# A change to a kernel

A Trainium2 kernel in raw Bass. Each change is traced through the code before it is run; then its result is given, and at the end why.

## The inputs

From the reference program:

~~~python
kernel_name = 'mk_lm_tower_d1_tok_ids768_r4_3e7bb3'
~~~

The reference program's inputs, by name, type and shape:

~~~text
x: int32 [64, 128]
fside_BSS_adj_cooc: float32 [64, 128, 128]
itok_BS_1_30519: int32 [64, 128]
fside_BSS_adj_het: float32 [64, 128, 128]
itok_BS_0_30521: int32 [64, 128]
fside_BSS_adj_isg: float32 [64, 128, 128]
itok_BS_1_30520: int32 [64, 128]
L0_tok_word_emb: float32 [30522, 192]
L0_tok_pos_emb: float32 [128, 192]
L0_tok_W_cooc: float32 [16, 192]
L0_tok_b_cooc: float32 [16]
L0_tok_W_het: float32 [16, 192]
L0_tok_b_het: float32 [16]
L0_tok_W_isg: float32 [16, 192]
L0_tok_b_isg: float32 [16]
L0_tok_W_proj: float32 [192, 240]
L0_tok_b_proj: float32 [192]
L0_tok_ln_gamma: float32 [192]
L0_tok_ln_beta: float32 [192]
L0_attn_w1: float32 [16, 3]
L0_attn_b1: float32 [16]
L0_attn_w2: float32 [16, 16]
L0_attn_b2: float32 [16]
L0_attn_w3: float32 [192, 16]
L0_attn_b3: float32 [192]
L0_attn_freq: float32 [16]
L0_attn_deltas_abs: float32 [192]
L0_attn_bias: float32 [192]
L0_ffn_Wr: float32 [8, 192]
L0_ffn_Wi: float32 [8, 768, 192]
L0_ffn_bi: float32 [8, 768]
L0_ffn_Wo: float32 [8, 192, 768]
L0_ffn_bo: float32 [8, 192]
~~~

## The kernel

This version passes the check below. Parts that the changes do not touch are left out, as marked.

~~~python
from contextlib import ExitStack
import concourse.bass as bass
from concourse import mybir
B, S, D = 64, 128, 192
V = 30522
GRAPHS, GD = 3, 16
E, F = 8, 768
D0 = 128
D1 = D - D0
PG = D1 + GRAPHS * GD
Q = 4
NQ = B // Q
FC = F // 128
WI, WO = 2 * F, FC * D
WE = WI + WO
UP, DOWN = WI + FC, WO + D
BLOB = UP + DOWN
XROW = 2 * D + 4
TS = 256
NT = (2 * B * S + E * (TS - 1)) // TS
NC = NT * TS // 128
CC = 8
UNITS = D // CC
CHUNKS = UNITS // 2
RING = 6
KG = GRAPHS * Q
QG = 4
GRP = QG * Q
NG = NQ // QG
XR = D // D1
HC = D // 2
HALF = B // 2
PAIRS = HALF // 2
NA = NQ // 2
TA = 25
PC0 = (0, 2 * TA)
PCN = (2 * TA, NC - 2 * TA)
W3 = 2
WK = 3
WB = 2
FIRST = 3
AHEAD = 5
RX = 6
RY = 3
TG = 16
TBS = (HALF // TG, B // TG)
FAR = 65536.0
ID_0 = float((127 + 7 - B) * S)
NFFT = 2 * S
EPS_TOK, EPS_LN = 1e-12, 1e-5
TWO_PI = 6.283185307179586
C1 = 6.28125
C2 = 0.0019350051879882812
C3 = TWO_PI - C1 - C2
MAGIC = 12582912.0
SPARE = 2 * TS
LATE = 8
def tower(nc, t, out):
    fp32, bf16, i32, u32 = mybir.dt.float32, mybir.dt.bfloat16, mybir.dt.int32, mybir.dt.uint32
    ALU, ACT, AX = mybir.AluOpType, mybir.ActivationFunctionType, mybir.AxisListType
    ctx = ExitStack()
    with ctx:
        def sb(name, shape, dt=fp32):
            return ctx.enter_context(nc.sbuf_tensor(name, shape, dt))
        def sem(name):
            return ctx.enter_context(nc.semaphore(name))
        def repeat(ap, at, n):
            dims = [list(d) for d in ap.ap]
            dims.insert(at, [0, n])
            return bass.AP(tensor=ap.tensor, offset=ap.offset, ap=dims)
        def reverse(ap):
            dims = [list(d) for d in ap.ap]
            step, n = dims[-1]
            dims[-1] = [-step, n]
            return bass.AP(tensor=ap.tensor, offset=ap.offset + step * (n - 1), ap=dims)
        def after(eng, semaphore, value):
            if not isinstance(value, int) or value > 0:
                eng.wait_ge(semaphore, value)
        out_rows = out[0:B * S, :].rearrange("(b s) d -> b s d", s=S)
        kpad_d = nc.dram_tensor("kpad_d", (D, NFFT), fp32).ap()
        xtab_d = nc.dram_tensor("xtab_d", (B * S, XROW // 2), fp32).ap()
        blob_d = nc.dram_tensor("blob_d", (E, 128, BLOB), fp32).ap()
        def parts(room):
            up_w, down_w = room[:, 0:UP], room[:, UP:BLOB]
            return (up_w[:, 0:WI // 2].bitcast(bf16), up_w[:, WI // 2:WI].bitcast(bf16), up_w[:, WI:UP],
                    down_w[:, 0:WO // 2].bitcast(bf16), down_w[:, WO // 2:WO].bitcast(bf16), down_w[:, WO:DOWN])
# ... lines 87 to 96 left out
        pick_b = sb("pick_b", [128, Q])
        ids_i = sb("ids_i", [128, 1 + GRAPHS, B], i32)
        wp0 = sb("wp0", [128, D])
        wp1 = sb("wp1", [PG, D])
        posb = sb("posb", [128, D])
        scale_shift = sb("scale_shift", [128, 2 * D])
        gamma, beta = scale_shift[:, 0:D], scale_shift[:, D:2 * D]
        wg = sb("wg", [128, 2, GRAPHS, 128])
        gbias = sb("gbias", [128, 1])
        wr = sb("wr", [128, XR, 128])
# ... lines 107 to 113 left out
        emb_g = sb("emb_g", [128, 2, Q, D])
        ev_g = sb("ev_g", [128, 2, GRAPHS, Q, D])
        adj_s = sb("adj_s", [128, 2, GRAPHS, Q, 128])
        gt_s = sb("gt_s", [128, 2, KG])
        gsum = [ev_g[:, p, 0, 0:GRAPHS, :].rearrange("p b d -> p (b d)") for p in range(2)]
        xt0 = sb("xt0", [128, 2, Q * 128])
        xt1 = sb("xt1", [128, 2, Q * 128])
# ... lines 121 to 134 left out
        PART = HALF * XROW // 2
        U_room = sb("U", [128, 2 * PART])
        Ut = [U_room[:, x * PART:x * PART + D * HALF].rearrange("p (c b) -> p c b", b=HALF) for x in range(2)]
        xrow_f = [U_room[:, x * PART:(x + 1) * PART].rearrange("p (b x) -> p b x", b=HALF) for x in range(2)]
        wst = sb("wst", [128, WE])
        blob = sb("blob", [128, BLOB])
        raw_w = [wst[:, :], U_room[:, PART:PART + WE]]
        split_w = [blob[:, :], U_room[:, PART + WE:PART + WE + BLOB]]
        old_adj = adj_s[:, :, :, :, :].rearrange("p a j q h -> p (a j q h)")
        old_ev = ev_g[:, :, :, :, :].rearrange("p a g q d -> p (a g q d)")
# ... lines 145 to 147 left out
        UNIT = CC * 128
# ... lines 149 to 157 left out
        def hot_room(room, x, at, width):
            n = TBS[x] * width
            return room[:, at:at + 2 * n].bitcast(bf16).rearrange("p (a m n i) -> p a m n i", a=2, m=TBS[x], i=2)
# ... lines 161 to 179 left out
        def of_part(room, x):
            return room[:, E * HALF * x:E * HALF * (x + 1)].rearrange("p (e b) -> p e b", e=E)
# ... lines 182 to 199 left out
        late = sb("late", [1, LATE], i32)
        wbuf = [U_room[:, w * BLOB:(w + 1) * BLOB] for w in range(WB)]
        at_h = [0]
        def carve_h(n):
            at_h[0] += n
            assert at_h[0] <= D * HALF
            return flat[:, at_h[0] - n:at_h[0]]
        hf = [carve_h(FC * TS).rearrange("p (f n) -> p f n", f=FC) for _ in range(W3)]
        hh = [carve_h(FC * TS // 2).bitcast(bf16).rearrange("p (f n) -> p f n", f=FC) for _ in range(W3)]
        hl = [carve_h(FC * TS // 2).bitcast(bf16).rearrange("p (f n) -> p f n", f=FC) for _ in range(W3)]
        xg_f = blob[:, 0:RX * XROW].rearrange("p (a h x) -> p a h x", a=RX, h=2)
        xs = wst[:, 0:4 * D].bitcast(bf16).rearrange("p (a h x) -> p a h x", a=2, h=2)
        xgT = wst[:, 4 * D:4 * D + W3 * 3 * TS // 2].bitcast(bf16).rearrange("p (a c n) -> p a c n", a=W3, c=3)
        yo = wst[:, 8 * D:8 * D + RY * 2 * D].rearrange("p (a h d) -> p a h d", a=RY, h=2)
        wk = sb("wk", [128, WK, 2])
        bank = [ctx.enter_context(nc.psum_tensor(f"bank{i}", [128, 512], fp32)) for i in range(8)]
        conv_bank, turn_bank, score_bank = 6, 7, 7
        rank_bank, sum_bank = 6, 7
        up_bank = (2, 4, 5)
        down_bank = (1, 3)
        loaded = sem("loaded")
        ids_in = sem("ids_in")
        cast_done = sem("cast_done")
        filt_step = sem("filt_step")
        filt_in = sem("filt_in")
        filt_arg = sem("filt_arg")
        kpad_stored = sem("kpad_stored")
        kready = sem("kready")
        dec_done = sem("dec_done")
        pos_done = sem("pos_done")
        pos_t = sem("pos_t")
        pos_ts = sem("pos_ts")
        adj_in = [sem(f"adj_in{p}") for p in range(2)]
        emb_in = [sem(f"emb_in{p}") for p in range(2)]
        ev_in = [[sem(f"ev_in{p}{j}") for j in range(GRAPHS)] for p in range(2)]
        pool_turn = sem("pool_turn")
        sp_turn = sem("sp_turn")
        summed = sem("summed")
        colsum = sem("colsum")
        cs_ready = sem("cs_ready")
        emb_t = sem("emb_t")
        xt_ready = sem("xt_ready")
        gvec = sem("gvec")
        gsum_ready = sem("gsum_ready")
        gpick = sem("gpick")
        gt_ready = sem("gt_ready")
        gfeat = sem("gfeat")
        gfeat_ready = sem("gfeat_ready")
        proj = sem("proj")
        proj_read = sem("proj_read")
        ln_ready = sem("ln_ready")
        rows_done = sem("rows_done")
        moments_done = sem("moments_done")
        w_in = [sem(f"w_in{p}") for p in range(2)]
        bias_in = [sem(f"bias_in{p}") for p in range(2)]
        w_hi = sem("w_hi")
        w_lo = sem("w_lo")
        w_out = [sem(f"w_out{p}") for p in range(2)]
        toep_in = [[sem(f"toep_in{x}{s}") for s in range(RING)] for x in range(2)]
        conv_out = [sem(f"conv_out{x}") for x in range(2)]
        conv_copied = [sem(f"conv_copied{x}") for x in range(2)]
        conv = [sem(f"conv{x}") for x in range(2)]
        conv_read = [sem(f"conv_read{x}") for x in range(2)]
        ln_done = [sem(f"ln_done{x}") for x in range(2)]
        xrow_out = [sem(f"xrow_out{x}") for x in range(2)]
        h_out = [sem(f"h_out{x}") for x in range(2)]
        spare_out = sem("spare_out")
        xn_t = [sem(f"xn_t{x}") for x in range(2)]
        var_ready = sem("var_ready")
        seed_ready = sem("seed_ready")
        xnT_ready = [sem(f"xnT_ready{x}") for x in range(2)]
        logits = [sem(f"logits{x}") for x in range(2)]
        gap_ready = sem("gap_ready")
        experts_at = sem("experts_at")
        eid_turned = sem("eid_turned")
        router_mean = sem("router_mean")
        router_ready = sem("router_ready")
        exp_done = sem("exp_done")
        wts_done = sem("wts_done")
        hot_ready = sem("hot_ready")
        ranks = sem("ranks")
        eid_done = sem("eid_done")
        hot_q_ready = [sem(f"hot_q_ready{x}") for x in range(2)]
        hot_s_ready = [sem(f"hot_s_ready{x}") for x in range(2)]
# ... lines 284 to 302 left out
        N_LOADS = 17
        def landed_by(q):
            return 16 * (q // 2 + 1)
        def advance(route, n):
            for _ in range(n):
                next(route, None)
        def load_toep(eng, x, u):
            src = bass.AP(tensor=kpad_d.tensor, offset=u * (CC * NFFT), ap=[[1, 128], [NFFT, CC], [1, 128]])
            eng.dma_start(toep[x][u % RING], src).then_inc(toep_in[x][u % RING], 16)
        @block.sync
        def _(sp):
            n = [0]
            def load(dst, src):
                n[0] += 1
                sp.dma_start(dst, src).then_inc(loaded, 16)
            sp.dma_start(ids_i[:, :, :], t["ids"].rearrange("p (j b) -> p j b", j=1 + GRAPHS)).then_inc(ids_in, 16)
            load(cst[:, :], t["cst"])
            load(wp0[:, :], t["WpT"][0:D0, :])
            load(wp1[:, :], t["WpT"][D0:D0 + PG, :])
            load(pos[:, :], t["pos"])
            load(bproj[:, :], t["b_proj"].partition_broadcast(128))
            load(scale_shift[:, :], t["gamma_beta"].partition_broadcast(128))
            pitch = 2 * GRAPHS * 128
            for c, first, rows in ((0, 0, D0), (1, 128 - D1, D1)):
                own = bass.AP(tensor=wg, offset=first * pitch + c * GRAPHS * 128 + D1,
                              ap=[[pitch, rows], [128 + GD, GRAPHS], [1, GD]])
                load(own, t["WgT"][c * D0:c * D0 + rows, :].rearrange("d (j g) -> d j g", j=GRAPHS))
            load(gbias[D1:PG, :], t["gbias"])
            for h in range(2):
                e = slice(h * E, (h + 1) * E)
                load(wr[:, h, e], t["WrT"][0:D0, :])
                load(wr[h * D1:(h + 1) * D1, 2, e], t["WrT"][D0:D, :])
            load(filt[:, 0, 0:3], t["filt"][0:D0, :])
            load(filt[0:D1, 1, 0:3], t["filt"][D0:D, :])
            load(net[:, 0:19 + D], t["net"])
            load(net[0:3, 19 + D:35 + D + S], t["net_in"])
            assert n[0] == N_LOADS, n[0]
            def load_adj(i, p):
                for j in range(GRAPHS):
                    sp.dma_start(adj_s[:, p, j, :, :].rearrange("p r h -> p (r h)"),
                                 t["adj"][j][i * Q:(i + 1) * Q, :, :].rearrange("b (c r) h -> (b c) (r h)", r=Q)).then_inc(adj_in[p], 16)
            def load_raw(e):
                sp.dma_start(raw_w[e % 2], t["wsrc"][e:e + 1, :, :].rearrange("e p x -> p (e x)")).then_inc(w_in[e % 2], 16)
            def load_biases(e):
                p = e % 2
                sp.dma_start(parts(split_w[p])[2], t["bi"][e:e + 1, :, :].rearrange("e p x -> p (e x)")).then_inc(bias_in[p], 16)
                sp.dma_start(parts(split_w[p])[5],
                             t["bo"][e:e + 1, :, :].rearrange("e o x -> o (e x)").to_broadcast([128, D])).then_inc(bias_in[p], 16)
            def store_expert(e):
                p = e % 2
                sp.wait_ge(bias_in[p], 32 * (e // 2 + 1))
                sp.wait_ge(w_lo, e + 1)
                sp.dma_start(blob_d[e:e + 1, :, :].rearrange("e p x -> p (e x)"), split_w[p]).then_inc(w_out[p], 16)
            load_adj(0, 0)
            load_adj(1, 1)
            for e in range(2):
                load_raw(e)
                load_biases(e)
            for i in range(NQ - 2):
                sp.wait_ge(colsum, i + 1)
                load_adj(i + 2, i % 2)
                if 1 <= i <= E:
                    store_expert(i - 1)
                    if i + 1 < E:
                        load_raw(i + 1)
                if 2 <= i < E:
                    sp.wait_ge(w_out[i % 2], 16 * (i // 2))
                    sp.sem_inc(sp_turn, 1)
                    load_biases(i)
                if i == 2:
                    sp.wait_ge(kready, 2)
                    sp.dma_start(kpad_d[0:D0, :], kT[:, 0, :]).then_inc(kpad_stored, 16)
                    sp.dma_start(kpad_d[D0:D, :], kT[0:D1, 1, :]).then_inc(kpad_stored, 16)
                    sp.dma_start(out[B * S:B * S + SPARE, :].rearrange("(a p) d -> p a d", p=128),
                                 repeat(zero_f[:, :], 1, SPARE // 128)).then_inc(spare_out, 16)
                if i == 7:
                    sp.wait_ge(kpad_stored, 32)
                    for u in range(4):
                        load_toep(sp, 0, u)
                if i == 8:
                    sp.wait_ge(w_out[0], 16 * E // 2)
                    for u in range(4, RING):
                        load_toep(sp, 0, u)
            def store_rows(x):
                sp.wait_ge(conv_read[x], CHUNKS)
                for g in range(2):
                    b = slice(HALF * x + GRP * g, HALF * x + GRP * (g + 1))
                    sp.dma_start(out_rows[b, :, :].rearrange("b s d -> s b d"), Hs[:, b, :]).then_inc(h_out[x], 16)
            def store_inputs(x):
                sp.wait_ge(wts_done, x + 1)
                for g in range(2):
                    first = HALF * x + GRP * g
                    sp.wait_ge(ln_done[x], QG * (g + 1))
                    sp.dma_start(xtab_d[first * S:(first + GRP) * S, :].rearrange("(b s) x -> s b x", s=S),
                                 xrow_f[x][:, GRP * g:GRP * (g + 1), :]).then_inc(xrow_out[x], 16)
            store_rows(0)
            sp.wait_ge(gpick, NQ)
            sp.wait_ge(proj, NQ)
            for u in range(RING):
                load_toep(sp, 1, u)
            store_inputs(0)
            for p in range(2):
                sp.wait_ge(w_out[p], 16 * E // 2)
            sp.wait_ge(xrow_out[0], 32)
            sp.wait_ge(eid_done, 1)
            def expert(q):
                return sp.value_load(eid[0:1, q:q + 1], min_val=0, max_val=E - 1)
            def load_up(e, w):
                sp.dma_start(wbuf[w][:, 0:UP], blob_d[bass.ds(e, 1), :, 0:UP].rearrange("e p x -> p (e x)")).then_inc(wi_in[w], 16)
            def load_down(e, w):
                sp.dma_start(wbuf[w][:, UP:BLOB], blob_d[bass.ds(e, 1), :, UP:BLOB].rearrange("e p x -> p (e x)")).then_inc(wo_in[w], 16)
            for w in range(WB):
                load_up(expert(w), w)
                load_down(expert(w), w)
            def reload_up(q, w):
                e, held = expert(q), expert(q - WB)
                sp.wait_ge(gelu, FC // 2 * (q - WB + 1))
                sp.sem_inc(sp_turn, 1)
                with sp.If(e != held):
                    load_up(e, w)
                with sp.Else():
                    sp.sem_inc(wi_in[w], 16)
            def reload_down(q, w):
                e, held = expert(q), expert(q - WB)
                sp.wait_ge(biased, q - WB + 1)
                sp.sem_inc(sp_turn, 1)
                with sp.If(e != held):
                    load_down(e, w)
                with sp.Else():
                    sp.sem_inc(wo_in[w], 16)
# ... lines 433 to 450 left out
        def _(pool):
            def gathers(i):
                p = i % 2
                if i > 0:
                    pool.wait_ge(ev_in[1 - p][0], 16 * Q * ((i - 1) // 2 + 1))
                after(pool, emb_t, i - 1)
                for b in range(Q):
                    pool.indirect_dma_start(emb_g[:, p, b, :], None, t["word_emb"],
                                            bass.IndirectOffsetOnAxis(ap=ids_i[:, 0, i * Q + b:i * Q + b + 1], axis=0)).then_inc(emb_in[p], 16)
                after(pool, gpick, i - 1)
                for j in range(GRAPHS):
                    if j == 2:
                        pool.wait_ge(emb_in[p], 16 * Q * (i // 2 + 1))
                    elif i > 0:
                        pool.wait_ge(ev_in[1 - p][j + 1], 16 * Q * ((i - 1) // 2 + 1))
                    for b in range(Q):
                        pool.indirect_dma_start(ev_g[:, p, j, b, :], None, t["word_emb"],
                                                bass.IndirectOffsetOnAxis(ap=ids_i[:, 1 + j, i * Q + b:i * Q + b + 1], axis=0)).then_inc(ev_in[p][j], 16)
            pool.wait_ge(ids_in, 16)
            for i in range(NQ):
                gathers(i)
            def fetch(q):
                after(pool, hid, q - RX + 1)
                for h in range(2):
                    pool.indirect_dma_start(xg_f[:, q % RX, h, :], None, xtab_d if q >= TA else xtab_d[0:HALF * S, :],
                                            bass.IndirectOffsetOnAxis(ap=id_g[:, 2 * q + h:2 * q + h + 1], axis=0)).then_inc(xg_in[q % RX], 16)
            held = {}
            def add_rows(q):
                before = held[q] if q in held else landed_by(q - 1)
                for h in range(2):
                    if q > 1:
                        pool.wait_ge(scat[h][q % 2], landed_by(q - 2))
                    if q > 0:
                        pool.wait_ge(scat[h][(q - 1) % 2], before)
                        pool.sem_inc(pool_turn, 1)
                pool.wait_ge(yo_ready, q + 1)
                for h in range(2):
                    pool.indirect_dma_start(out if q >= TA else out[0:HALF * S, :], bass.IndirectOffsetOnAxis(ap=id_s[:, 2 * q + h:2 * q + h + 1], axis=0), yo[:, q % RY, h, :], None,
                                            compute_op=ALU.add).then_inc(scat[h][q % 2], 16)
            def rows_stored(x):
                pool.wait_ge(xrow_out[x], 32)
                pool.wait_ge(ids_done, x + 1)
            rows_stored(0)
            for p in range(2):
                pool.wait_ge(w_out[p], 16 * E // 2)
            for q in range(FIRST):
                fetch(q)
            pool.wait_ge(h_out[0], 32)
            pool.wait_ge(spare_out, 16)
            fetched = FIRST
            for q in range(NT):
                if q == TA - 1:
                    rows_stored(1)
                    for k in range(LATE):
                        held[NT - LATE + k] = pool.value_load(late[0:1, k:k + 1], min_val=landed_by(NT - LATE - 3), max_val=landed_by(NT - 2))
                    pool.wait_ge(h_out[1], 32)
                limit = TA if q < TA - 1 else NT
                while fetched < min(limit, q + FIRST + 1 + min(q // 2, AHEAD - FIRST)):
                    fetch(fetched)
                    fetched += 1
                if q >= 2:
                    add_rows(q - 2)
            for q in range(NT - 2, NT):
                add_rows(q)
        @block.tensor
        def _(pe):
            mm = nc.tensor.matmul
            pe.wait_ge(loaded, 16 * N_LOADS)
            mm(bank[7][0:16, 0:128], w1T, net_z, start=True, stop=True).then_inc(filt_step, 1)
            nc.tensor.transpose(bank[1][:, 0:128], pos[:, 0:D0], cst[:, 0:128])
            nc.tensor.transpose(bank[1][0:D1, 128:256], pos[:, D0:D], cst[:, 0:128]).then_inc(pos_t, 1)
# ... lines 522 to 530 left out
            def filter_layer(n):
                pe.wait_ge(filt_in, n)
                if n == 1:
                    mm(bank[7][0:16, 128:256], w2T, sinb[:, 3, :], start=True, stop=True).then_inc(filt_step, 1)
                else:
                    mm(bank[7][:, 256:384], w3T[:, 0:D0], sinb[:, 4, :], start=True, stop=True)
                    mm(bank[7][0:D1, 384:512], w3T[:, D0:D], sinb[:, 4, :], start=True, stop=True).then_inc(filt_step, 1)
                    pe.wait_ge(kready, 2)
            def column_means(i, p):
                pe.wait_ge(summed, i + 1)
                after(pe, cs_ready, i)
                for j in range(GRAPHS):
                    k = p * KG + j * Q
                    last = mm(bank[0][:, k:k + Q], adj_s[:, p, j, 0, :], mean_w[:, :], start=True, stop=True)
                last.then_inc(colsum, 1)
            def turn_embeddings(i, p):
                after(pe, xt_ready, i)
                pe.wait_ge(emb_in[p], 16 * Q * (i // 2 + 1))
                for b in range(Q):
                    nc.tensor.transpose(bank[1][:, b * 128:(b + 1) * 128], emb_g[:, p, b, 0:D0], ident[:, :])
                    last = nc.tensor.transpose(bank[2][0:D1, b * 128:(b + 1) * 128], emb_g[:, p, b, D0:D], ident[:, :])
                last.then_inc(emb_t, 1)
            def graph_vectors(i, p, j):
                if j == 0:
                    pe.wait_ge(cs_ready, i + 1)
                    after(pe, gfeat_ready, i)
                pe.wait_ge(ev_in[p][j], 16 * Q * (i // 2 + 1))
                if j == 2:
                    after(pe, proj_read, i)
                n = min(D, 512 - j * D)
                for b in range(Q):
# ... lines 562 to 568 left out
            def graph_columns(i, p):
                pe.wait_ge(gsum_ready, i + 1)
                for j in range(GRAPHS):
                    for c, first in ((0, 0), (1, D - 128)):
                        last = mm(bank[3][:, 16 * c + j * Q:16 * c + (j + 1) * Q], gsum[p][:, j * D + first:j * D + first + 128], pick_b[:, :],
                                  start=True, stop=True)
                last.then_inc(gpick, 1)
            def graph_features(i):
                pe.wait_ge(gt_ready, i + 1)
                for j in range(GRAPHS):
                    for c in range(2):
                        last = mm(bank[3][:, 256:256 + Q], wg[:, c, j, :], gt_s[:, c, j * Q:(j + 1) * Q],
                                  start=j == 0 and c == 0, stop=j == GRAPHS - 1 and c == 1)
                last.then_inc(gfeat, 1)
            def project(i, p):
                after(pe, proj_read, i)
                pe.wait_ge(gfeat_ready, i + 1)
                for b in range(Q):
                    ps = bank[4 + b // 2][:, (b % 2) * D:(b % 2 + 1) * D]
                    mm(ps, xt0[:, p, b * 128:(b + 1) * 128], wp0[:, :], start=True, stop=False)
                    last = mm(ps, xt1[0:PG, p, b * 128:(b + 1) * 128], wp1[:, :], start=False, stop=True)
                last.then_inc(proj, 1)
            zero_b = zero_f[:, 0:64].bitcast(bf16)
            def route(x):
# ... lines 593 to 595 left out
                def products(c):
                    after(pe, conv_copied[x], c)
                    for u in (2 * c, 2 * c + 1):
                        pe.wait_ge(toep_in[x][u % RING], 16 * (u // RING + 1))
                    for at in range(2 * CC):
                        u = 2 * c + at // CC
                        last = mm(bank[conv_bank][32 * (at % 4):32 * (at % 4) + 32, at // 4 * 128:at // 4 * 128 + 128],
                                  Ut[x][:, 2 * CC * c + at, :], reverse(toep[x][u % RING][:, at % CC, :]), start=True, stop=True)
                    last.then_inc(conv_out[x], 1)
                def turn_products(c):
                    pe.wait_ge(conv_copied[x], c + 1)
                    after(pe, conv_read[x], c)
                    for k in range(4):
                        last = nc.tensor.transpose(bank[turn_bank][:, k * 128:(k + 1) * 128], turned_s[x][c % 2][:, k * 128:(k + 1) * 128], ident[:, :])
                    last.then_inc(conv[x], 1)
# ... lines 611 to 617 left out
                def turn_pair(h):
                    after(pe, xnT_ready[x], h)
                    to = bank[conv_bank]
                    b = HALF * x + 2 * h
                    for k in range(2):
                        nc.tensor.transpose(to[:, k * 128:(k + 1) * 128], Hs[:, b + k, 0:D0], ident[:, :])
                    nc.tensor.transpose(to[0:D1, 256:384], Hs[:, b, D0:D], ident[:, :])
                    last = mm(to[D1:128, 256:384], Hs[:, b + 1, D0:D], ident[:, :], start=True, stop=True)
                    last.then_inc(xn_t[x], 1)
                def score(h):
                    pe.wait_ge(xnT_ready[x], h + 1)
                    for r in range(XR):
                        last = mm(bank[score_bank][:, 2 * h * E:2 * h * E + 128], xnT[x][h % 2][:, r, :], wr[:, r, :], start=r == 0, stop=r == XR - 1)
                    last.then_inc(logits[x], 1)
# ... lines 632 to 696 left out
            def turn_rows(q):
                pe.wait_ge(x_lo, q + 1)
                for h in range(2):
                    for c in range(3):
                        last = nc.tensor.transpose(xT_ps[:, c * TS + h * 128:c * TS + h * 128 + 128],
                                                   xs[:, q % 2, h, c * 128:(c + 1) * 128], identb[:, :])
                last.then_inc(xg_t, 1)
            def up_tile(q):
# ... lines 705 to 709 left out
                for f in range(FC):
                    if f % 2 == 0:
                        after(pe, gelu, FC // 2 * (q - 1) + f // 2 + 1)
                    ps = bank[up_bank[f // 2]][:, (f % 2) * TS:(f % 2 + 1) * TS]
                    a = slice(f * 128, (f + 1) * 128)
                    r = slice(F + f * 128, F + (f + 1) * 128)
                    mm(ps, hi[:, a], x0, start=True, stop=False)
                    mm(ps, hi[:, a], x2, start=False, stop=False)
# ... lines 718 to 722 left out
            def down_half(q, h):
                it, w = q // WB, q % W3
                hi, lo = parts(wbuf[q % WB])[3:5]
                if h == 0:
                    pe.wait_ge(wo_in[q % WB], 16 * (it + 1))
                    pe.wait_ge(hid, q + 1)
                    after(pe, biased, q - W3 + 1)
                ps = bank[down_bank[w]][:, h * D:(h + 1) * D]
                for f in range(FC):
                    c = slice(f * D, (f + 1) * D)
                    n = slice(h * 128, (h + 1) * 128)
                    mm(ps, hh[w][:, f, n], hi[:, c], start=f == 0, stop=False)
                    mm(ps, hh[w][:, f, n], lo[:, c], start=False, stop=False)
# ... lines 736 to 739 left out
            def pieces(q):
                if q <= 6:
                    return 1, 0, 1
                if 7 <= q <= 11:
                    return 1, 1, 1
                if q in (12, 14, 15):
                    return 1, 0, 0
                if q == 16:
                    return 0, 0, 1
                return (1, 1, 1) if 17 <= q <= 21 else (0, 0, 0)
            turn_rows(0)
            for q in range(NT):
# ... lines 752 to 767 left out
        def _(act):
# ... lines 769 to 772 left out
            def filter_sine(n):
                act.wait_ge(filt_arg, n + 1)
                f(sinb[:, 3 + n, :], sinb[:, 2, :], ACT.Sin).then_inc(filt_in, 1)
            def filter_decay():
                trow = cst[:, 512:640]
                f(dec[:, 0, :], trow, ACT.Exp, scale=filt[:, 0, 3:4])
                f(dec[0:D1, 1, :], trow[0:D1, :], ACT.Exp, scale=filt[0:D1, 1, 3:4]).then_inc(dec_done, 1)
            filter_sine(0)
            act.wait_ge(cast_done, 1)
            act.wait_ge(loaded, 16 * N_LOADS)
            def column_copy(i, p):
                act.wait_ge(colsum, i + 1)
                after(act, gvec, i - 1)
                f(cs[:, p, 0:KG], bank[0][:, p * KG:(p + 1) * KG], ACT.Copy).then_inc(cs_ready, 1)
            def embedding_copy(i, p):
                act.wait_ge(emb_t, i + 1)
                after(act, proj, i - 1)
                f(xt0[:, p, :], bank[1][:, :], ACT.Copy)
                f(xt1[0:D1, p, :], bank[2][0:D1, :], ACT.Copy).then_inc(xt_ready, 1)
            def graph_sums(i, p):
                act.wait_ge(gvec, i + 1)
                n = 3 * D - 512
                f(gsum[p][:, 0:512], bank[3][:, :], ACT.Copy)
                f(gsum[p][:, 512:3 * D], bank[5][:, 2 * D:2 * D + n], ACT.Copy).then_inc(gsum_ready, 1)
            def graphs(i, p):
                act.wait_ge(gpick, i + 1)
                f(gt_s[:, 0, :], bank[3][:, 0:KG], ACT.Copy)
                f(gt_s[:, 1, :], bank[3][:, 16:16 + KG], ACT.Copy).then_inc(gt_ready, 1)
                act.wait_ge(gfeat, i + 1)
                f(xt1[D1:PG, p, :].rearrange("p (b s) -> p b s", b=Q), repeat(bank[3][D1:PG, 256:256 + Q], 2, 128), ACT.Relu,
                  bias=gbias[D1:PG, :]).then_inc(gfeat_ready, 1)
            def normal(i, p):
                act.wait_ge(ln_ready, i + 1)
                if i == NA:
                    act.wait_ge(w_out[1], 16 * E // 2)
                x, b0 = i // NA, i % NA * Q
                for b in range(Q):
                    last = f(Ut[x][:, :, b0 + b], Hs[:, i * Q + b, :], ACT.Identity,
                             scale=ln2[:, p, 0, b:b + 1], bias=ln2[:, p, 1, b:b + 1])
                last.then_inc(rows_done, 1)
            def split_hi(e):
                p = e % 2
                act.wait_ge(w_in[p], 16 * (e // 2 + 1))
                after(act, w_out[p], 16 * (e // 2))
                f(parts(split_w[p])[0], raw_w[p][:, 0:WI], ACT.Copy)
                f(parts(split_w[p])[3], raw_w[p][:, WI:WE], ACT.Copy).then_inc(w_hi, 1)
            def route(x):
                def copied(c):
                    act.wait_ge(conv_out[x], c + 1)
                    after(act, conv[x], c - 1)
                    f(turned_s[x][c % 2], bank[conv_bank][:, :], ACT.Copy).then_inc(conv_copied[x], 1)
                    for u in range(2 * c + RING, min(2 * c + RING + 2, UNITS)):
                        load_toep(act, x, u)
                for c in range(CHUNKS):
                    copied(c)
                    yield
                def turned_parts(h):
                    act.wait_ge(xn_t[x], h + 1)
                    after(act, logits[x], h - 1)
                    f(xnT[x][h % 2], bank[conv_bank][:, 0:384].rearrange("p (c n) -> p c n", c=3), ACT.Copy).then_inc(xnT_ready[x], 1)
                for h in range(PAIRS):
                    turned_parts(h)
                    yield
                act.wait_ge(var_ready, x + 1)
                f(seed[:, 1, :], seed[:, 0, :], ACT.Sqrt, scale=-2.0).then_inc(seed_ready, 1)
                yield
                act.wait_ge(gap_ready, x + 1)
                f(wsm[:, 1, :], wsm[:, 0, :], ACT.Exp).then_inc(exp_done, 1)
                yield
                def row_parts(n):
                    for at in range(HALF * x + Q * n, HALF * x + Q * n + Q):
                        last = f(xrow_f[x][:, at - HALF * x, 0:D], Hs[:, at, :], ACT.Identity, scale=ln3[:, 0, at:at + 1], bias=ln3[:, 1, at:at + 1])
                    last.then_inc(ln_done[x], 1)
                act.wait_ge(moments_done, x + 1)
                for n in range(4):
                    row_parts(n)
                    yield
                def scaled(g):
                    act.wait_ge(hot_q_ready[x], g + 1)
                    after(act, pick_used[x], g - 1)
                    for k in range(2):
                        m = slice(k * TBS[x] // 2, (k + 1) * TBS[x] // 2)
                        last = f(hot_s[x][:, g % 2, m, :, :], hot_q[x][:, g % 2, m, :, :], ACT.Copy, scale=powers[:, k, g:g + 1])
                    last.then_inc(hot_s_ready[x], 1)
                for g in range(TG):
                    scaled(g)
                    if g % 4 == 1:
                        row_parts(4 + g // 4)
                    yield
# ... lines 862 to 888 left out
            def row_hi(q):
                act.wait_ge(xg_in[q % RX], 32 * (q // RX + 1))
                after(act, xg_t, q - 1)
                f(xs[:, q % 2, :, 0:D], xg_f[:, q % RX, :, 0:D], ACT.Copy).then_inc(x_hi, 1)
            row_hi(0)
            act.wait_ge(h_out[0], 32)
            def hidden(q, c):
                w = q % W3
                bi = parts(wbuf[q % WB])[2]
                act.wait_ge(up, FC // 2 * q + c // 2 + 1)
                for d in (c, c + 1):
                    ps = bank[up_bank[c // 2]][:, (d % 2) * TS:(d % 2 + 1) * TS]
                    f(hh[w][:, d, :], ps, ACT.Gelu, bias=bi[:, d:d + 1])
                    last = f(hf[w][:, d, :], ps, ACT.Gelu, bias=bi[:, d:d + 1])
                last.then_inc(gelu, 1)
            late_route = route(1)
            def pieces(q):
# ... lines 906 to 919 left out
                if q == 16:
                    return 2, 1
                return (2, 1) if 17 <= q <= 21 else (0, 0)
            for q in range(NT):
                n = pieces(q)
                if q + 1 < NT:
                    row_hi(q + 1)
                after(act, down, q - W3 + 1)
                advance(late_route, n[0])
                for c in range(0, FC, 2):
# ... lines 930 to 936 left out
        def _(dve):
# ... lines 938 to 961 left out
            v.memset(wg[0:128 - D1, 1, :, :], 0.0)
            for j in range(GRAPHS):
                for c, first in ((0, 0), (1, 128 - D1)):
                    v.memset(wg[first:128, c, j, 0:D1 + j * GD], 0.0)
# ... lines 966 to 985 left out
            def filter_taps():
                dve.wait_ge(filt_step, 3)
                dve.wait_ge(dec_done, 1)
                for c, n in ((0, D0), (1, D1)):
                    kk = kT[0:n, c, 0:S]
                    v.tensor_scalar(kk, bank[7][0:n, 256 + 128 * c:384 + 128 * c], filt[0:n, c, 1:2], 1.0 / NFFT, ALU.add, ALU.mult)
                    fence()
                    v.tensor_tensor(kk, kk, dec[0:n, c, :], ALU.mult)
                    fence()
                    v.tensor_tensor(kT[0:n, c, S - 1:S], kT[0:n, c, S - 1:S], filt[0:n, c, 2:3], ALU.add).then_inc(kready, 1)
# ... lines 996 to 998 left out
            for h in range(2):
                e = slice(h * E, (h + 1) * E)
                half = slice(h * D1, (h + 1) * D1)
                v.tensor_tensor(wr[:, h, e], wr[:, h, e], bank[5][:, e], ALU.subtract)
                last = v.tensor_tensor(wr[half, 2, e], wr[half, 2, e], bank[5][half, e], ALU.subtract)
            last.then_inc(router_ready, 1)
            def rsqrt(n, out_ap, eps):
# ... lines 1006 to 1012 left out
                for step in range(3):
# ... lines 1014 to 1017 left out
                    fence()
                    v.scalar_tensor_tensor(out_ap if step == 2 else y, t, 1.5, y, ALU.add, ALU.mult)
                fence()
            def aggregate(n):
                fence()
                for b in range(n):
                    v.bn_aggr(mv[:, b, :], stats[:, b, :])
                fence()
            def moments(n, src):
                for b in range(n):
                    v.bn_stats(stats[:, b, :], src(b))
                aggregate(n)
            def rows(i, p, n):
# ... lines 1031 to 1035 left out
                fence()
                advance(early, n[1])
                moments(Q, lambda b: ys[:, p, b, :])
                rsqrt(Q, ln1[:, :], EPS_TOK)
                h = lambda b: Hs[:, i * Q + b, :]
                for b in range(Q):
                    v.scalar_tensor_tensor(ys[:, p, b, :], ys[:, p, b, :], mv[:, b, 0:1], gamma[:, :], ALU.subtract, ALU.mult)
                if (i + 1) * Q > B - 16:
                    dve.wait_ge(conv[0], CHUNKS)
                fence()
                for b in range(Q):
                    v.scalar_tensor_tensor(h(b), ys[:, p, b, :], ln1[:, b:b + 1], beta[:, :], ALU.mult, ALU.add)
                fence()
                advance(early, n[2])
                moments(Q, h)
                after(dve, rows_done, i - 1)
                rsqrt(Q, ln2[:, p, 0, :], EPS_LN)
                v.scalar_tensor_tensor(ln2[:, p, 1, :], mv[:, 0:Q, 0], -1.0, ln2[:, p, 0, :], ALU.mult, ALU.mult).then_inc(ln_ready, 1)
                fence()
            def split_lo(e):
                dve.wait_ge(w_hi, e + 1)
                p = e % 2
                hi_up, lo_up, _, hi_down, lo_down, _ = parts(split_w[p])
                v.tensor_tensor(lo_up, raw_w[p][:, 0:WI], hi_up, ALU.subtract)
                v.tensor_tensor(lo_down, raw_w[p][:, WI:WE], hi_down, ALU.subtract).then_inc(w_lo, 1)
            def row_sums(i, p):
                dve.wait_ge(adj_in[p], 16 * GRAPHS * (i // 2 + 1))
                a = adj_s[:, p, :, :, :]
                v.tensor_tensor(a[:, :, 0:2, :], a[:, :, 0:2, :], a[:, :, 2:4, :], ALU.add)
                fence()
                v.tensor_tensor(a[:, :, 0, :], a[:, :, 0, :], a[:, :, 1, :], ALU.add).then_inc(summed, 1)
            def route(x):
                every = slice(HALF * x, HALF * (x + 1))
                def add_conv(c):
                    dve.wait_ge(conv[x], c + 1)
                    h = Hs[:, every, 2 * CC * c:2 * CC * (c + 1)]
                    v.tensor_tensor(h, h, bank[turn_bank][:, :].rearrange("p (c b) -> p b c", b=HALF), ALU.add).then_inc(conv_read[x], 1)
                    fence()
                def block_stats(k):
                    r = k // 4
                    for b in range(k % 4 * (HALF // 4), (k % 4 + 1) * (HALF // 4)):
                        v.bn_stats(hstats[:, b, r, :], Hs[:, HALF * x + b, r * D1:(r + 1) * D1])
                for c in range(CHUNKS):
                    add_conv(c)
                    yield
                    if c in (5, 9):
                        block_stats((c - 5) // 4)
                        yield
                for k in range(2, 4 * XR):
                    block_stats(k)
                    yield
                fence()
                for b in range(HALF):
# ... lines 1089 to 1139 left out
                if x == 0:
                    v.tensor_scalar(cnti[:, 0, :], counts, 0.0, None, ALU.add)
                else:
                    v.scalar_tensor_tensor(cnti[:, 0, :], counts, float(TS - 1), done_e[:, :], ALU.add, ALU.subtract)
                fence()
# ... lines 1145 to 1154 left out
                if x == 0:
# ... lines 1156 to 1166 left out
                    some = oh[:, :, 0:HALF, :]
                else:
                    v.tensor_tensor(sl[x][:, 0:HALF, :], held_rank[:, :, :], repeat(done_e[:, :], 1, HALF), ALU.subtract)
                    v.tensor_tensor(sl[x][:, HALF:B, :], place, repeat(done_e[:, :], 1, HALF), ALU.subtract)
# ... lines 1171 to 1201 left out
                def one_hot(to, places, g, wide):
                    here = places[:, g, :, :].rearrange("p k (m i) -> p (k m) i", i=2)
                    return v.tensor_tensor(to, repeat(iota_r[:, 0:wide, :], 1, TBS[x]), repeat(here, 2, wide), ALU.is_equal)
                raw = bank[rank_bank][0:1, :]
                for g in range(TG):
                    after(dve, hot_s_ready[x], g - 1)
                    one_hot(hot_q[x][:, g % 2, :, :, :], slq[x], g, ncol[x]).then_inc(hot_q_ready[x], 1)
                    after(dve, pick_used[x], g - 1)
                    one_hot(hot_p[x][:, g % 2, :, :, :], slp[x], g, 128).then_inc(hot_p_ready[x], 1)
                    if g == 1:
                        dve.wait_ge(eid_turned, x + 1)
                        first, n = (0, TA) if x == 0 else (TA, NT - TA)
                        v.tensor_scalar(eid[:, first:first + n], raw[:, 0:n], float(E - 1), None, ALU.min).then_inc(eid_done, 1)
                    if g == 2 and x == 1:
                        here = NT - TA - LATE
                        assert (NT - LATE) % 2 == 1
# ... lines 1218 to 1229 left out
                first, n = (PC0, PCN)[x]
                cols = slice(first, first + n)
                sums = lambda i: bank[sum_bank][:, i * n:(i + 1) * n]
                v.tensor_scalar(id_f[:, cols], sums(0), 2.0 ** -B, None, ALU.mult)
# ... lines 1234 to 1275 left out
            def row_lo(q):
                dve.wait_ge(x_hi, q + 1)
                rows, split = xg_f[:, q % RX, :, :], xs[:, q % 2, :, :]
                v.tensor_tensor(split[:, :, D:D + D1], rows[:, :, D0:D], split[:, :, D0:D], ALU.subtract)
                v.tensor_tensor(split[:, :, D + D1:2 * D], rows[:, :, 0:D0], split[:, :, 0:D0], ALU.subtract).then_inc(x_lo, 1)
            def transposed(q, w):
                dve.wait_ge(xg_t, q + 1)
                v.tensor_copy(xgT[:, w, :, :], bank[0][:, :].bitcast(bf16)[:, 0:3 * TS].rearrange("p (c n) -> p c n", c=3)).then_inc(xgT_ready, 1)
            def weights(q, w):
                for h in range(2):
                    v.scalar_tensor_tensor(wk[:, w, h:h + 1], xg_f[:, q % RX, h, D + 1:D + 2], row_k[:, 2 * q + h:2 * q + h + 1],
                                           xg_f[:, q % RX, h, D:D + 1], ALU.mult, ALU.add)
            def split_hidden(q, w, blocks):
                for c in blocks:
                    dve.wait_ge(gelu, FC // 2 * q + c // 2 + 1)
                    last = v.tensor_tensor(hl[w][:, c:c + 2, :], hf[w][:, c:c + 2, :], hh[w][:, c:c + 2, :], ALU.subtract)
                return last
            def bias_out(q):
                w, x = q % W3, q % RY
                for h in range(2):
                    if q >= RY:
                        dve.wait_ge(scat[h][(q - RY) % 2], landed_by(q - RY))
                dve.wait_ge(down, q + 1)
                v.tensor_tensor(yo[:, x, :, :], bank[down_bank[w]][:, 0:2 * D].rearrange("p (h d) -> p h d", h=2),
                                repeat(parts(wbuf[q % WB])[5], 1, 2), ALU.add).then_inc(biased, 1)
                fence()
                for h in range(2):
                    last = v.tensor_scalar(yo[:, x, h, :], yo[:, x, h, :], wk[:, q % WK, h:h + 1], None, ALU.mult)
                last.then_inc(yo_ready, 1)
            late_route = route(1)
            def pieces(q):
# ... lines 1307 to 1318 left out
                if 13 <= q <= 15:
                    return 1, 1
                return (1, 2) if 16 <= q <= 21 else (0, 0)
            row_lo(0)
            transposed(0, 0)
            dve.wait_ge(h_out[0], 32)
            for q in range(NT):
                n = pieces(q)
                weights(q, q % WK)
                if q + 1 < NT:
                    row_lo(q + 1)
                after(dve, down, q - W3 + 1)
                if q == 0:
                    transposed(1, 1)
# ... lines 1333 to 1344 left out
def kernel(**inputs):
# ... lines 1346 to 1349 left out
    L = "L0_tok_"
# ... lines 1351 to 1354 left out
    cst = np.concatenate([np.eye(128, dtype=np.float32), (r[:, None] < r[None, :]).astype(np.float32),
                          np.tile(np.arange(256, dtype=np.float32), (128, 1)), np.tile(t[::-1], (128, 1)), r[:, None],
# ... lines 1357 to 1361 left out
    rest = wiT[:, D0:, :]
    wsrc = np.concatenate([wiT[:, :D0, :], np.concatenate([rest, rest], axis=1),
                           Wo.transpose(0, 2, 1).reshape(E, FC, 128, D).transpose(0, 2, 1, 3).reshape(E, 128, FC * D)], axis=2)
    ids = np.stack([a["x"], a["itok_BS_1_30519"], a["itok_BS_0_30521"], a["itok_BS_1_30520"]])
    col = lambda x: x[:, None]
    arrays = {
# ... lines 1368 to 1378 left out
        "net_in": np.concatenate([a["L0_attn_w1"].T, zT], axis=1),
        "wsrc": wsrc, "bi": a["L0_ffn_bi"].reshape(E, FC, 128).transpose(0, 2, 1), "bo": a["L0_ffn_bo"][:, None, :],
    }
    nc = bacc.Bacc("TRN2", target_bir_lowering=False, num_devices=1)
    feeds, handles = {}, {}
    for name, x in arrays.items():
        feeds[f"in_{name}"] = np.ascontiguousarray(x)
        handles[name] = nc.dram_tensor(f"in_{name}", x.shape, mybir.dt.from_np(x.dtype), kind="ExternalInput").ap()
    handles["adj"] = [handles[f"adj{j}"] for j in range(GRAPHS)]
    out = nc.dram_tensor("out_0", (B * S + SPARE, D), mybir.dt.float32, kind="ExternalOutput").ap()
    tower(nc, handles, out)
# ... lines 1390 to 1392 left out
~~~

## The check

Each version is built for the chip and then run in the instruction-level simulator with its race detector on. The run must end, and the outputs must be finite and agree with the reference within bounds. A version can fail by a data race, a semaphore race, a deadlock, NaN or inf, wrong values, a read of memory that it has not written, or a refusal by the build. The simulator fills memory that was never written with NaN and refuses most reads of bytes that still belong to an earlier tile. The race detector takes semaphore waits and drains, with what follows from them, as order. Queue order serves between TensorE's matmuls and transposes, except in the row-tile case below; on another engine it does not order a compute instruction's write after an earlier compute instruction's read, whatever the distance. It also counts as data races, when nothing orders them, two engines on one PSUM bank and 32-partition quadrant, reads included; two matmuls from different row tiles of one tiling mode into one bank and quadrant; and two Pool instructions in which different Q7 cores both read or both write the same 16 partitions, the cores being counted from each operand's start partition. A wait on an engine's compute instruction covers its earlier compute instructions. Most reads of SBUF or PSUM bytes last written under another tensor's name are refused, padding included.

## Change 1, to the kernel above

~~~diff
--- before.py
+++ after.py
@@ -54,6 +54,7 @@
 C3 = TWO_PI - C1 - C2
 MAGIC = 12582912.0
 SPARE = 2 * TS
+THIRDS = 3
 LATE = 8
 def tower(nc, t, out):
     fp32, bf16, i32, u32 = mybir.dt.float32, mybir.dt.bfloat16, mybir.dt.int32, mybir.dt.uint32
@@ -339,10 +340,17 @@
             assert n[0] == N_LOADS, n[0]
             def load_adj(i, p):
                 for j in range(GRAPHS):
+                    if j == 2:
+                        sp.wait_ge(adj_in[p], 16 * (GRAPHS * (i // 2) + 1))
                     sp.dma_start(adj_s[:, p, j, :, :].rearrange("p r h -> p (r h)"),
                                  t["adj"][j][i * Q:(i + 1) * Q, :, :].rearrange("b (c r) h -> (b c) (r h)", r=Q)).then_inc(adj_in[p], 16)
             def load_raw(e):
-                sp.dma_start(raw_w[e % 2], t["wsrc"][e:e + 1, :, :].rearrange("e p x -> p (e x)")).then_inc(w_in[e % 2], 16)
+                p = e % 2
+                for k in range(THIRDS):
+                    x = slice(k * WE // THIRDS, (k + 1) * WE // THIRDS)
+                    if k == 2:
+                        sp.wait_ge(w_in[p], 16 * (THIRDS * (e // 2) + 1))
+                    sp.dma_start(raw_w[p][:, x], t["wsrc"][e:e + 1, :, x].rearrange("e p x -> p (e x)")).then_inc(w_in[p], 16)
             def load_biases(e):
                 p = e % 2
                 sp.dma_start(parts(split_w[p])[2], t["bi"][e:e + 1, :, :].rearrange("e p x -> p (e x)")).then_inc(bias_in[p], 16)
@@ -352,7 +360,11 @@
                 p = e % 2
                 sp.wait_ge(bias_in[p], 32 * (e // 2 + 1))
                 sp.wait_ge(w_lo, e + 1)
-                sp.dma_start(blob_d[e:e + 1, :, :].rearrange("e p x -> p (e x)"), split_w[p]).then_inc(w_out[p], 16)
+                for k in range(THIRDS):
+                    x = slice(k * BLOB // THIRDS, (k + 1) * BLOB // THIRDS)
+                    if k == 2:
+                        sp.wait_ge(w_out[p], 16 * (THIRDS * (e // 2) + 1))
+                    sp.dma_start(blob_d[e:e + 1, :, x].rearrange("e p x -> p (e x)"), split_w[p][:, x]).then_inc(w_out[p], 16)
             load_adj(0, 0)
             load_adj(1, 1)
             for e in range(2):
@@ -361,12 +373,14 @@
             for i in range(NQ - 2):
                 sp.wait_ge(colsum, i + 1)
                 load_adj(i + 2, i % 2)
+                sp.wait_ge(adj_in[i % 2], 16 * (GRAPHS * (i // 2 + 1) + 2))
                 if 1 <= i <= E:
                     store_expert(i - 1)
+                    sp.wait_ge(w_out[1 - i % 2], 16 * (THIRDS * ((i - 1) // 2) + 2))
                     if i + 1 < E:
                         load_raw(i + 1)
                 if 2 <= i < E:
-                    sp.wait_ge(w_out[i % 2], 16 * (i // 2))
+                    sp.wait_ge(w_out[i % 2], 16 * THIRDS * (i // 2))
                     sp.sem_inc(sp_turn, 1)
                     load_biases(i)
                 if i == 2:
@@ -378,10 +392,13 @@
                 if i == 7:
                     sp.wait_ge(kpad_stored, 32)
                     for u in range(4):
+                        if u >= 2:
+                            sp.wait_ge(toep_in[0][u - 2], 16)
                         load_toep(sp, 0, u)
                 if i == 8:
-                    sp.wait_ge(w_out[0], 16 * E // 2)
+                    sp.wait_ge(w_out[0], 16 * THIRDS * E // 2)
                     for u in range(4, RING):
+                        sp.wait_ge(toep_in[0][u - 2], 16)
                         load_toep(sp, 0, u)
             def store_rows(x):
                 sp.wait_ge(conv_read[x], CHUNKS)
@@ -402,7 +419,7 @@
                 load_toep(sp, 1, u)
             store_inputs(0)
             for p in range(2):
-                sp.wait_ge(w_out[p], 16 * E // 2)
+                sp.wait_ge(w_out[p], 16 * THIRDS * E // 2)
             sp.wait_ge(xrow_out[0], 32)
             sp.wait_ge(eid_done, 1)
             def expert(q):
@@ -492,7 +509,7 @@
                 pool.wait_ge(ids_done, x + 1)
             rows_stored(0)
             for p in range(2):
-                pool.wait_ge(w_out[p], 16 * E // 2)
+                pool.wait_ge(w_out[p], 16 * THIRDS * E // 2)
             for q in range(FIRST):
                 fetch(q)
             pool.wait_ge(h_out[0], 32)
@@ -804,7 +821,7 @@
             def normal(i, p):
                 act.wait_ge(ln_ready, i + 1)
                 if i == NA:
-                    act.wait_ge(w_out[1], 16 * E // 2)
+                    act.wait_ge(w_out[1], 16 * THIRDS * E // 2)
                 x, b0 = i // NA, i % NA * Q
                 for b in range(Q):
                     last = f(Ut[x][:, :, b0 + b], Hs[:, i * Q + b, :], ACT.Identity,
@@ -812,8 +829,8 @@
                 last.then_inc(rows_done, 1)
             def split_hi(e):
                 p = e % 2
-                act.wait_ge(w_in[p], 16 * (e // 2 + 1))
-                after(act, w_out[p], 16 * (e // 2))
+                act.wait_ge(w_in[p], 16 * THIRDS * (e // 2 + 1))
+                after(act, w_out[p], 16 * THIRDS * (e // 2))
                 f(parts(split_w[p])[0], raw_w[p][:, 0:WI], ACT.Copy)
                 f(parts(split_w[p])[3], raw_w[p][:, WI:WE], ACT.Copy).then_inc(w_hi, 1)
             def route(x):
~~~

### Trace

1. The hunks, in order.
 - `THIRDS = 3` is a new constant.
 - `load_adj`: a wait on `adj_in[p]` before the third DMA, `j == 2`.
 - `load_raw`: one DMA into `raw_w[p]` becomes three column slices. Each adds 16 to `w_in[p]`, with a wait before the third.
 - `store_expert`: one DMA to `blob_d` becomes three slices. Each adds 16 to `w_out[p]`, with a wait before the third.
 - SP loop: a wait on `adj_in` after `load_adj(i + 2, i % 2)`, a wait on `w_out[1 - i % 2]` after `store_expert(i - 1)`, and the `w_out` threshold before `load_biases(i)` scaled by three.
 - `load_toep` at `i == 7` and `i == 8`: waits on `toep_in[0][u - 2]`, and a scaled `w_out[0]` threshold.
 - Final `w_out` waits on SP and Pool, the one in `normal`, and the two in `split_hi`, all scaled by three.

2. Slices. WI = 1536, WO = 1152, so WE = 2688 and a third is 896: columns 0:896, 896:1792, 1792:2688. UP = 1536 + 6 = 1542, DOWN = 1152 + 192 = 1344, so BLOB = 2886 and a third is 962: 0:962, 962:1924, 1924:2886. Both divide exactly, so the union covers the former range without overlap. The source `t["wsrc"][e:e + 1, :, x]` and the destination are both 128 by 896. The operands are plain fp32 SP copies with partitions in dim 0. Shapes close.

3. Full-count thresholds. E = 8, so each parity handles four experts. `w_in[p]` reaches 48 per expert. `split_hi(e)` waits for 48*(e//2 + 1): 48 for e=0, 144 for e=4, 192 for e=7. `w_out[p]` reaches 48 per expert. The wait before `load_biases(2)` is 48, stored by `store_expert(0)` at i=1. The final waits are 16*3*8//2 = 192, which is four experts times 48. The printed consumers agree. Some neighbouring code is left out, such as parts of `route` and `rows`; no count is assumed there.

4. Can the new waits hang? `load_adj(0, 0)` issues j=0 and j=1, then waits for 16 while 32 are on the way. In the loop at i=0, `load_adj(2, 0)` starts from 48, waits for 16*(3*1+1) = 64, issues j=2, and the following wait is 16*(3*1+2) = 80 out of 96. At i=13, `load_adj(15, 1)` starts from 16*3*7 = 336, waits for 352, then 368 out of 384. `load_raw(4)` starts from 96 on `w_in[0]` and waits for 112. `store_expert(7)` at i=8 starts from 144 on `w_out[1]`, waits for 160, then 176. Every threshold is supplied by DMAs already issued on SP, so no cycle arises here.

5. Which increments meet the wait in `load_adj`? For i=0, p=0, before the wait:
 - j=0 DMA: `.then_inc(adj_in[p], 16)`.
 - j=1 DMA: the same semaphore, another 16.
 - then `sp.wait_ge(adj_in[p], 16 * (GRAPHS * (i // 2) + 1))`, which is 16.
 Nothing waits between the first two DMAs. The Trainium skill's DMA page states that a semaphore counts the SDMA engines that finish independently, and that with two DMAs in flight on one semaphore a wait for the first one's count can pass before the first has fully landed. Eight increments from j=0 and eight from j=1 meet 16. So do sixteen of either. The wait can therefore be met by different increments.

6. Does SP issue order or the ring close that? The same page says completion is not FIFO per issuing engine, and that data descriptors of a later DMA may finish before an earlier one's. So the value 16 does not name j=0. No separate semaphore per DMA exists: `adj_in` has one entry per parity.

7. Is data endangered by that early release? The third DMA writes `adj_s[:, p, 2]`, disjoint from j=0 and j=1. Its old readers are covered by `colsum`, i + 1, since `column_means` reads adj and `row_sums` precedes it through `summed`. DVE reads only after 48*(i//2 + 1), the full count. So values and memory order survive; the defect lies in the semaphore wait itself.

8. The same pattern elsewhere. After `load_adj(2, 0)` the wait for 80 can be met while any of the three DMAs still lacks increments, two of them possibly outstanding at once. In `load_raw(0)`, slices k=0 and k=1 both raise `w_in[0]` and the wait for 16 is ambiguous. In `store_expert(0)`, `w_out[0]` has the same wait at 16, then the loop's wait at 32 with up to three stores outstanding. These are partial-count waits on shared semaphores, all certain to be executed.

9. Does the earlier code have such a wait? `bias_in` is awaited at 32 for its two DMAs, `kpad_stored` at 32 for two, `xg_in` at 32 per fetch, `adj_in` at 48, `loaded` at 16*17. Each of these is the full sum of what was issued, which no subset meets. The new waits differ in kind.

10. The `toep_in` waits. Slots have their own semaphores. u=2 waits for `toep_in[0][0]` at 16, supplied only by u=0; u=4 and u=5 wait for slots 2 and 3. ACT reloads slot 0 with u=6 only after `conv_out[0]`, whose products waited for slots 0 and 1 at 16. The reload therefore cannot supply the first 16. These waits name one DMA each and close.

11. Overwrite checks. `load_raw(i + 1)` still follows `store_expert(i - 1)`, whose `sp.wait_ge(w_lo, e + 1)` covers DVE's last read of `raw_w`, and `w_lo` follows `w_hi` for ACT's read. `load_biases(i)` waits for the complete `w_out`, 48*(i//2). `split_hi(e)` waits for the complete store as well. No data race appears in these paths.

12. Weighing. Slices, totals, data order and progress hold. What remains is the set of partial waits on a semaphore shared by DMAs in flight, first met at `load_adj(0, 0)` on `adj_in[0]` at 16, present on every schedule. The check lists such a wait as a semaphore race. The uncertainty is whether the detector credits two copies of one SP queue with an order; the skill denies one. The forecast is a semaphore race.

Verdict before the run: it fails with a semaphore race (chance of passing: 22 in 100).

### Result

The version failed with a semaphore race.

~~~text
SemaphoreRace: SP (I-73) waits for semaphore $112 adj_in0 >= 16, which can be met by SP (I-70) (incremented it to 16) and also by SP (I-71) (incremented it to 32): on hardware the wait may pass after either.
~~~

## Trying a fix

Step 5 found it: I-70 and I-71 are the `j == 0` and `j == 1` copies of `load_adj(0, 0)`, I-73 the wait for 16. Step 8's partial waits on `w_in` and `w_out` repeat it. Each wait before a third copy must count both copies issued, hence `+ 2`.

~~~diff
--- before.py
+++ after.py
@@ -342,5 +342,5 @@
                 for j in range(GRAPHS):
                     if j == 2:
-                        sp.wait_ge(adj_in[p], 16 * (GRAPHS * (i // 2) + 1))
+                        sp.wait_ge(adj_in[p], 16 * (GRAPHS * (i // 2) + 2))
                     sp.dma_start(adj_s[:, p, j, :, :].rearrange("p r h -> p (r h)"),
                                  t["adj"][j][i * Q:(i + 1) * Q, :, :].rearrange("b (c r) h -> (b c) (r h)", r=Q)).then_inc(adj_in[p], 16)
@@ -350,5 +350,5 @@
                     x = slice(k * WE // THIRDS, (k + 1) * WE // THIRDS)
                     if k == 2:
-                        sp.wait_ge(w_in[p], 16 * (THIRDS * (e // 2) + 1))
+                        sp.wait_ge(w_in[p], 16 * (THIRDS * (e // 2) + 2))
                     sp.dma_start(raw_w[p][:, x], t["wsrc"][e:e + 1, :, x].rearrange("e p x -> p (e x)")).then_inc(w_in[p], 16)
             def load_biases(e):
@@ -364,5 +364,5 @@
                     x = slice(k * BLOB // THIRDS, (k + 1) * BLOB // THIRDS)
                     if k == 2:
-                        sp.wait_ge(w_out[p], 16 * (THIRDS * (e // 2) + 1))
+                        sp.wait_ge(w_out[p], 16 * (THIRDS * (e // 2) + 2))
                     sp.dma_start(blob_d[e:e + 1, :, x].rearrange("e p x -> p (e x)"), split_w[p][:, x]).then_inc(w_out[p], 16)
             load_adj(0, 0)
~~~

Each wait now takes the whole sum issued on its semaphore, since earlier rounds are complete through `colsum`, `w_lo` or the store wait in `split_hi`. The third copy is ordered after that wait, so the later loop waits at `+ 2` are also unambiguous and still leave at most one copy outstanding. The counts are reachable, 32 first and 48 in total. The remaining risk is an unseen count in left-out code. Chance of passing: 92 in 100.

The patched version passed the check.

The run confirms that the three counts of `+ 2` reach the end without a refusal; it was not run on a chip. It tested no hunk alone. The fault is cured with more order than needed: the third copy no longer overlaps the second, and the loop's waits at `+ 2` become redundant. "Must count both copies" is too strong: a semaphore per copy would also do. "48 in total" holds per load or expert; `w_out` ends at 192.

## Why change 1 failed

The deciding rule is that, for DMAs on one semaphore, an increment which a wait did not count is safe only when it is ordered after the wait or after the increments that the wait counted; the second copy's is ordered after neither. The Trainium skill's DMA page gives the reason, as steps 5 and 6 say. Before the change, the wait on `adj_in` took 48 per load, the sum of all three copies, and `w_in` and `w_out` took 16 per expert from one copy each.

By the printed code only the checker objects: the ambiguous wait merely paces the `j == 2` copy, which writes a disjoint slice, and `row_sums` still waits for the full 48. An early pass would loosen the throttle, not corrupt data.

The trace in hindsight. The forecast was right, and steps 5 and 6 decided it. Recounted, the slices (896, 962), 48 per expert, 192 at the end, and 336, 352, 368 and 384 all hold. The doubt in step 12, whether the detector orders the completions of two copies on one SP queue, is settled for a wait on the one semaphore that both copies raise: there it does not. The message does not name the further waits of step 8, so the failing run did not test them singly. The patched version raises those before a third copy and keeps the loop's waits on `adj_in` and `w_out`, which it makes unambiguous. It leaves the `toep_in` waits of step 10 as they were, and they passed.

To carry over. When one DMA is split or a wait is added part-way through a group of DMAs on one semaphore, check for each awaited count that every increment which it leaves out is ordered after the wait or after the increments that it counts. Copies in flight together meet neither, so there the wait has to count them all, or the copies that it leaves out need another semaphore. The loop's waits at `+ 2` in the patched version are partial counts too, and they are safe because the third copy is issued after a wait for the other two.
